# A change to a kernel

A Trainium2 kernel in raw Bass. Each change is traced through the code before it is run; then its result is given, and at the end why.

## The inputs

From the reference program:

~~~python
kernel_name = 'mk_gnn_resnorm_d4_gnn_r32_ae50f5'
~~~

The reference program's inputs, by name, type and shape:

~~~text
x: float32 [3125, 128]
src: int32 [100000]
dst: int32 [100000]
edge_type_500: int32 [100000]
L0_gnn_rel_emb: float32 [500, 128]
L0_gnn_W_neighbor: float32 [128, 128]
L0_gnn_loop_weight: float32 [128, 128]
L1_gnn_query_kernel: float32 [128, 128]
L1_gnn_query_bias: float32 [128]
L1_gnn_key_kernel: float32 [128, 128]
L1_gnn_key_bias: float32 [128]
L1_gnn_kernel: float32 [128, 128]
L1_gnn_bias: float32 [128]
L2_gnn_weight: float32 [128, 128]
L3_gnn_W1: float32 [128, 128]
L3_gnn_b1: float32 [128]
L3_gnn_W2: float32 [128, 128]
L3_gnn_b2: float32 [128]
~~~

## The kernel

This version passes the check below. Parts that the changes do not touch are left out, as marked.

~~~python
import concourse.bass as bass
from concourse import mybir
from contextlib import ExitStack
F32, BF16, F16, I32 = mybir.dt.float32, mybir.dt.bfloat16, mybir.dt.float16, mybir.dt.int32
ALU = mybir.AluOpType
ACT = mybir.ActivationFunctionType
AX = mybir.AxisListType
ds = bass.ds
N = 3125
E = 100000
D = 128
P = 128
NREL = 500
SB = -(-N // P)
TB = -(-NREL // P)
CW = 448
NC = -(-N // CW)
NP = NC * CW
# ... lines 19 to 31 left out
class Steps:
# ... lines 33 to 37 left out
    def done_here(self):
        self.n += 1
        self.eng.sem_inc(self.sem, 1)
# ... lines 41 to 45 left out
def hold(eng, sem, value, passed):
    eng.wait_ge(sem, value)
    eng.sem_inc(passed, 1)
class Mem:
    pass
def allocate(nc, ctx):
# ... lines 52 to 56 left out
    m.passed = ctx.enter_context(nc.semaphore("passed"))
    m.minus_half = sb("minus_half", [P, SB + NRB], F32)
    m.ps = ctx.enter_context(nc.psum_tensor("ps", [P, 8, 512], F32))
    m.bank = [m.ps[:, i, :] for i in range(8)]
    return m
def edge_tables(nc, m, src, dst, typ, base_d, t):
    with ExitStack() as ctx:
# ... lines 64 to 87 left out
        turned = ctx.enter_context(nc.semaphore("tables_turned"))
# ... lines 89 to 128 left out
        def _(v):
# ... lines 130 to 151 left out
            for j in range(14):
                k, h = j // 2, j % 2
                n = 4 * TG if h == 0 else 3 * TG
                v.wait_ge(turned, j + 1)
# ... lines 156 to 161 left out
            v.wait_ge(turned, 15)
# ... lines 163 to 166 left out
        def _(pe):
            pe.wait_ge(idr, 1)
            pe.wait_ge(ready, 1)
            for j in range(14):
# ... lines 171 to 173 left out
                for g in range(4 if h == 0 else 3):
                    last = nc.tensor.transpose(m.bank[j % 6][:, g * TG:(g + 1) * TG], fl[:, k, 4 * h + g, :],
                                               m.ident[0:TG, 0:TG])
                last.then_inc(turned, 1)
            nc.tensor.transpose(m.bank[7][0:1, 0:TG], worst[:, 0:1], m.ident[0:TG, 0:TG]).then_inc(turned, 1)
def count_edges(nc, m, t):
    with ExitStack() as ctx:
        sb = lambda name, shape, dt: ctx.enter_context(nc.sbuf_tensor(name, shape, dt))
        widths = (W * SB, W * TB, P, P)
        hot = [[sb(f"hot{k}{h}", [P, U, n], BF16) for h in range(2)] for k, n in enumerate(widths)]
        names = ("hot_ready mm_done bank_free src_added any_keys any_hot any_used any_summed any_copied").split()
        (hot_ready, mm_done, bank_free, src_added, any_keys, any_hot, any_used, any_summed, any_copied) = \
            (ctx.enter_context(nc.semaphore(n)) for n in names)
        block = ctx.enter_context(nc.Block())
# ... lines 188 to 193 stand in the diff
            v.sem_inc(src_added, 1)
            def one_hots(r, h, ready):
                for k in range(4):
                    n = widths[k]
                    last = v.tensor_tensor(hot[k][h][:, :, :],
                                           t.iota[:, 0:n].unsqueeze(1).to_broadcast([P, U, n]),
                                           t.key[k][:, ds(U * r, U)].unsqueeze(2).to_broadcast([P, U, n]),
                                           op=ALU.is_equal)
                last.then_inc(ready, 1)
            def add(r, h):
                _, base = nc.values_load_multi_w_load_instructions(
                    t.base[0:1, ds(U * r, U)], engines=(mybir.EngineType.DVE,), min_val=0, max_val=N - 1,
                    skip_runtime_bounds_check_because="minima of node numbers")
                for u in range(U):
# ... lines 208 to 227 left out
            with v.Else():
                FAR = 10000.0
                v.sem_inc(any_used, 2)
                with v.Fori(0, NW) as w:
# ... lines 232 to 248 left out
                    v.tensor_copy(t.rt[:, :, ds(w * W, W)],
                                  m.bank[1][:, 0:W * TB].rearrange("p (b d) -> p b d", d=W)).then_inc(any_copied, 1)
        @block.tensor
        def _(pe):
            bad = pe.value_load(t.bad[0:1, 0:1], min_val=0, max_val=1)
            with pe.If(bad == 0):
                with pe.Fori(0, NU // 2) as i:
                    for h in range(2):
                        r = 2 * i + h
                        pe.wait_ge(hot_ready, r + 1)
                        for u in range(U):
                            pe.wait_ge(bank_free, U * r + u + 1)
                            nc.tensor.matmul(m.bank[U * h + u][:, 0:W * SB], hot[2][h][:, u, :],
                                             hot[0][h][:, u, :], start=True, stop=True)
                            nc.tensor.matmul(m.bank[U * h + u][:, W * SB:W * (SB + TB)], hot[3][h][:, u, :],
# ... lines 264 to 270 stand in the diff
                            for u in range(U):
                                start, stop = first and h + u == 0, final and h == 1 and u == U - 1
                                nc.tensor.matmul(m.bank[0][:, 0:W * SB], hot[2][h][:, u, :],
                                                 hot[0][h][:, u, :], start=start, stop=stop)
                                last = nc.tensor.matmul(m.bank[1][:, 0:W * TB], hot[3][h][:, u, :],
                                                        hot[1][h][:, u, :], start=start, stop=stop)
                            last.then_inc(any_used, 1)
                    pair(0, True, False)
                    with pe.Fori(1, NU // 2 - 1) as i:
                        pair(i, False, False)
                    pair(NU // 2 - 1, False, True)
                    pe.sem_inc(any_summed, 1)
def chunk_rows(a, c):
    return a[ds(c * CW, CW), :].rearrange("(j p) f -> p j f", p=RB)
# ... lines 285 to 289 left out
def load_and_split(nc, m, tag, rows, scale, parts):
    with ExitStack() as ctx:
        x = ctx.enter_context(nc.sbuf_tensor(f"{tag}_split_x", [P, SB, D], F32))
        loaded = ctx.enter_context(nc.semaphore(f"{tag}_all_loaded"))
        step = ctx.enter_context(nc.semaphore(f"{tag}_split_step"))
# ... lines 295 to 299 left out
        def _(v):
            s = Steps(v, step)
            v.wait_ge(loaded, 16)
            if scale is not None:
                s.link(v.tensor_tensor(x[:, :, :], x[:, :, :], scale[:, :].unsqueeze(2).to_broadcast([P, SB, D]),
                                       op=ALU.mult))
            split3(v, s, [q[:, :, :] for q in parts], x[:, :, :])
def relation_sums(nc, m, t, rel, aggr_d):
    with ExitStack() as ctx:
        sb = lambda name, shape, dt: ctx.enter_context(nc.sbuf_tensor(name, shape, dt))
        x = sb("rel_x", [P, TB, D], F32)
        parts = [sb(f"rel_part{k}", [P, TB, D], BF16) for k in range(3)]
        out = sb("rel_out", [P, CW], F32)
        loaded = ctx.enter_context(nc.semaphore("rel_loaded"))
        zeroed = ctx.enter_context(nc.semaphore("rel_zeroed"))
        step = ctx.enter_context(nc.semaphore("rel_step"))
        split = ctx.enter_context(nc.semaphore("rel_split"))
# ... lines 317 to 336 stand in the diff
            split3(v, s, [q[:, :, :] for q in parts], x[:, :, :])
# ... lines 338 to 350 stand in the diff
                                                t.rt[:, b, ds(c * CW, CW)],
                                                start=k + b == 0, stop=k == 2 and b == TB - 1)
                last.then_inc(summed, 1)
def degrees(nc, m, deg_d):
    with ExitStack() as ctx:
        sb = lambda name, shape, dt: ctx.enter_context(nc.sbuf_tensor(name, shape, dt))
        ones = sb("deg_ones", [P, 1], BF16)
        row = sb("deg_row", [1, ND], F32)
        junk = sb("deg_junk", [P, NP], BF16)
        outdeg = sb("out_deg", [P, SB], F32)
        rowed = ctx.enter_context(nc.semaphore("deg_rowed"))
        oned = ctx.enter_context(nc.semaphore("deg_oned"))
        summed = ctx.enter_context(nc.semaphore("deg_summed"))
        stored = ctx.enter_context(nc.semaphore("deg_stored"))
# ... lines 365 to 369 left out
        def _(sp):
            sp.wait_ge(rowed, NC + 2)
# ... lines 372 to 379 left out
        def _(pe):
            pe.wait_ge(oned, 1)
            with pe.Fori(0, NC) as c:
# ... lines 383 to 400 left out
        def _(v):
            v.memset(ones[:, :], 1.0).then_inc(oned, 1)
            v.memset(row[:, :], 0.0).then_inc(rowed, 1)
            v.wait_ge(rowed, 1)
            with v.Fori(0, NC) as c:
# ... lines 406 to 414 left out
def layer_norm(v, s, m, y, o, st, mv, sd, normed, rooted, c):
# ... lines 416 to 421 left out
    last.then_inc(normed, 1)
    v.wait_ge(rooted, 2 * c + 2)
# ... lines 424 to 427 left out
def inverse_roots(pool, m, mv, sd, normed, rooted, c):
    pool.wait_ge(normed, c + 1)
    pool.tensor_tensor(sd[:, :], mv[:, :, 1], m.eps[0:RB, :], op=ALU.add).then_inc(rooted, 1)
    pool.wait_ge(rooted, 2 * c + 1)
    pool.tensor_tensor(sd[:, :], sd[:, :], m.minus_half[0:RB, 0:RPC], op=ALU.pow).then_inc(rooted, 1)
def store_rows(sp, out, o, c, stored):
    if out.shape[0] >= NP or not isinstance(c, int) or c < NC - 1:
        sp.dma_start(chunk_rows(out, c), o[:, :, :]).then_inc(stored, 16)
        return 16
    full = (N - c * CW) // RB
    at = c * CW + full * RB
    sp.dma_start(out[c * CW:at, :].rearrange("(j p) f -> p j f", p=RB), o[:, 0:full, :]).then_inc(stored, 16)
    sp.dma_start(out[at:N, :], o[0:N - at, full, :]).then_inc(stored, 16)
    return 32
def graph_conv(nc, m, tag, parts, weight, post, out, residual=None, bias=None, loop_weight=None, aggr_d=None,
               relu=False, norm=True):
    with ExitStack() as ctx:
        sb = lambda name, shape, dt: ctx.enter_context(nc.sbuf_tensor(f"{tag}_{name}", shape, dt))
        w = sb("w", [P, D], F32)
        wl = sb("wl", [P, D], F32)
        bb = sb("bias", [RB, D], F32)
        aggt = sb("aggt", [P, CW], F32)
        aggr = sb("aggr", [P, CW], F32)
        xr = sb("xr", [RB, RPC, D], F32)
        xt = sb("xt", [P, CW], F32)
        y = sb("y", [RB, RPC, D], F32)
        o = sb("o", [RB, RPC, D], F32)
        st = sb("st", [RB, RPC, 6], F32)
# ... lines 456 to 471 stand in the diff
            if bias is not None:
# ... lines 473 to 490 stand in the diff
                    for b in range(SB):
                        last = nc.tensor.matmul(bank_agg[:, 0:CW], parts[k][:, b, :], m.at[:, b, ds(c * CW, CW)],
                                                start=k + b == 0, stop=k == 2 and b == SB - 1)
                last.then_inc(summed, 1)
                if loop_weight is not None:
                    pe.wait_ge(rows_loaded, 16 * nl * (c + 1))
                    for j in range(RPC):
# ... lines 498 to 509 stand in the diff
                last.then_inc(mixed, 1)
        @block.scalar
        def _(act):
# ... lines 513 to 523 stand in the diff
            if norm:
                with pool.Fori(0, NC) as c:
# ... lines 526 to 539 stand in the diff
                if bias is not None:
                    s.link(v.tensor_tensor(y[:, :, :], y[:, :, :], bb[:, :].unsqueeze(1).to_broadcast(flat),
                                           op=ALU.add))
                if loop_weight is not None:
                    s.link(v.tensor_tensor(y[:, :, :], y[:, :, :],
                                           bank_loop[0:RB, :].rearrange("p (j f) -> p j f", f=D), op=ALU.add))
                if relu:
                    s.link(v.tensor_single_scalar(y[:, :, :], y[:, :, :], 0.0, op=ALU.max))
                if residual is not None:
                    v.wait_ge(rows_loaded, 16 * nl * (c + 1))
# ... lines 550 to 556 stand in the diff
                    v.tensor_copy(o[:, :, :], y[:, :, :]).then_inc(finished, 1)
                return s.n
            v.wait_ge(w_loaded, 16 * nw)
            n = 1 + (bias is not None) + (loop_weight is not None) + relu + (residual is not None) + \
                (RPC + 1 if norm else 0)
            with v.Fori(0, NC) as c:
                s = Steps(v, step, n * c)
                assert body(c, s) == n
HEADS = 8
HD = D // HEADS
NX = 6
KS = NX * HD
KM = KS + 3
Q_PIECES = (0, 1, 0, 1, 2, 0)
K_PIECES = (0, 0, 1, 1, 0, 2)
VW = 32
DG = 5
NDG = SB // DG
def add_loops(nc, m, tag, sign):
    with ExitStack() as ctx:
        block = ctx.enter_context(nc.Block())
        @block.vector
        def _(v):
            for b in range(SB):
                a = m.at[:, b, b * P:(b + 1) * P]
                v.tensor_tensor(a, a, m.identb[:, :], op=ALU.add if sign > 0 else ALU.subtract)
def turn_counts(nc, m, ad):
    with ExitStack() as ctx:
        rows = [ctx.enter_context(nc.sbuf_tensor(f"turn_rows{h}", [P, ND], BF16)) for h in range(2)]
# ... lines 586 to 598 stand in the diff
                                                start=True, stop=True)
                    last.then_inc(turned, 1)
        def copy_out(half, copy, wait, i, h):
            wait(turned, 2 * i + 1 + half)
            lo, n = ((0, first), (first, second))[half]
            full = n // 4
            copy(rows[h][:, lo * P:(lo + 4 * full) * P].rearrange("p (k n) -> p k n", n=512),
                 m.ps[:, 4 * half:4 * half + full, :], n % 4 == 0)
            if n % 4:
                copy(rows[h][:, (lo + 4 * full) * P:(lo + n) * P],
# ... lines 609 to 620 stand in the diff
                body(2 * k + 1, 1, k)
# ... lines 622 to 633 stand in the diff
                body(2 * k + 1, 1, k)
# ... lines 635 to 650 stand in the diff
        w = sb("w", [P, 3, D], F32)
        b2 = sb("b2", [P, 2], F32)
        xr = sb("xr", [RB, RPC, D], F32)
        xt = sb("xt", [P, CW], F32)
        qk = [sb(f"qk{k}", [P, CW], F32) for k in range(2)]
        pieces = [sb(f"pieces{k}", [P, 3, CW], BF16) for k in range(2)]
        vals = sb("vals", [RB, RPC, HEADS, VW], F32)
# ... lines 658 to 672 stand in the diff
                sp.dma_start(b2[:, k:k + 1], a.rearrange("(p a) -> p a", a=1)).then_inc(w_loaded, 16)
            sp.wait_ge(oned, 1)
            for h in range(HEADS):
                sp.dma_start(ks[KS:KM, h, :], onesb[:, :]).then_inc(padded, 16)
            for a in (qs, ks):
# ... lines 678 to 697 stand in the diff
                for j in range(RPC):
                    last = nc.tensor.transpose(m.bank[0][:, j * RB:(j + 1) * RB], xr[:, j, :], m.ident[0:RB, 0:RB])
# ... lines 700 to 727 stand in the diff
            v.memset(vals[:, :, :, HD + 1:VW], 0.0)
            v.memset(vals[:, :, :, HD:HD + 1], 1.0).then_inc(vset, 1)
# ... lines 730 to 744 stand in the diff
def score_maxima(nc, m, qs, ks):
    with ExitStack() as ctx:
        sb = lambda name, shape, dt: ctx.enter_context(nc.sbuf_tensor("max_" + name, shape, dt))
        HH = HEADS // 2
        mall = sb("mall", [P, SB, HEADS], F32)
        with ExitStack() as c2:
            sb2 = lambda name, shape, dt: c2.enter_context(nc.sbuf_tensor("max_" + name, shape, dt))
            kk = sb2("keys", [KS, HH, NP], BF16)
            q = [sb2(f"q{i}", [KS, HH, P], BF16) for i in range(2)]
            mask = sb2("mask", [P, NC, CW], BF16)
            junk = [sb2(f"junk{i}", [P, 4 - i, CW], BF16) for i in range(2)]
            mx = sb2("mx", [P, HH, 2], F32)
            names = "keys_loaded q_used scored maxed masked stepped".split()
            sems = {n: c2.enter_context(nc.semaphore("max_" + n)) for n in names}
            keys_loaded, q_used, scored, maxed, masked, stepped = (sems[n] for n in names)
            block = c2.enter_context(nc.Block())
            q_loaded = [c2.enter_context(nc.semaphore(f"max_q_loaded{i}")) for i in range(2)]
            banks = (slice(0, 4), slice(4, NC))
            per = 2 * HH
            @block.sync
            def _(sp):
# ... lines 766 to 776 stand in the diff
                    with sp.Fori(0, SB // 2) as i:
                        load(2 * i + 1, (at + 1) % 2, at + 2 * i)
                        load(2 * i + 2, at % 2, at + 2 * i + 1)
            @block.tensor
            def _(pe):
                for hh in range(2):
                    at = hh * SB
                    def scores(b, slot, uses):
                        r = at + b
                        pe.wait_ge(q_loaded[slot], 16 * uses)
                        for h in range(HH):
                            for part in range(2):
                                pe.wait_ge(maxed, per * r + 2 * h + part + 1)
                                for k in range(4 - part):
                                    last = nc.tensor.matmul(m.bank[4 * part + k][:, 0:CW], q[slot][:, h, :],
                                                            kk[:, h, (4 * part + k) * CW:(4 * part + k + 1) * CW],
                                                            start=True, stop=True)
                                last.then_inc(scored, 1)
                    pe.wait_ge(keys_loaded, 16 * (hh + 1))
                    scores(0, at % 2, at // 2 + 1)
                    with pe.Fori(0, SB // 2) as i:
                        scores(2 * i + 1, (at + 1) % 2, (at + 1) // 2 + 1 + i)
# ... lines 799 to 804 stand in the diff
                    at = hh * SB
                    with v.Fori(0, SB) as b:
                        r = at + b
                        v.tensor_single_scalar(mask[:, :, :],
                                               m.at[:, ds(b, 1), 0:NP].rearrange("p a (k n) -> p (a k) n", n=CW),
                                               1.0, op=ALU.min).then_inc(masked, 1)
                        v.wait_ge(masked, r + 1)
                        for h in range(HH):
                            for part in range(2):
                                v.wait_ge(scored, per * r + 2 * h + part + 1)
                                hold(v, maxed, per * r + 2 * h + part + 1, m.passed)
                                v.tensor_tensor_reduce(
                                    out=junk[part][:, :, :],
                                    in0=m.ps[:, banks[part], 0:CW], in1=mask[:, banks[part], :], scale=1.0, scalar=0.0, op0=ALU.mult, op1=ALU.max, accum_out=mx[:, h, part:part + 1])\
                                 .then_inc(maxed, 1)
# ... lines 820 to 826 stand in the diff
            rows = sb2("rows", [3 * HEADS, ND], BF16)
            step = c2.enter_context(nc.semaphore("neg_step"))
            split = c2.enter_context(nc.semaphore("neg_split"))
            turned = c2.enter_context(nc.semaphore("neg_turned"))
            rowed = c2.enter_context(nc.semaphore("neg_rowed"))
            stored = c2.enter_context(nc.semaphore("neg_stored"))
            block = c2.enter_context(nc.Block())
            @block.vector
            def _(v):
                s = Steps(v, step)
                s.link(v.tensor_single_scalar(mall[:, :, :], mall[:, :, :], -1.0, op=ALU.mult))
                split3(v, s, [pcs[:, :, k, :] for k in range(3)], mall[:, :, :])
                v.memset(rows[0:1, 0:1], 0.0).then_inc(split, 1)
                v.wait_ge(split, 1)
                v.wait_ge(turned, 1)
# ... lines 842 to 844 left out
            def _(pe):
                pe.wait_ge(split, 1)
# ... lines 847 to 849 left out
                last.then_inc(turned, 1)
# ... lines 851 to 856 left out
def attend(nc, m, x1, qs, ks, vd, ad, bias, out):
    with ExitStack() as ctx:
        sb = lambda name, shape, dt: ctx.enter_context(nc.sbuf_tensor("att_" + name, shape, dt))
        q = sb("q", [KM, HEADS, CW], BF16)
        k = [sb(f"k{i}", [KM, HEADS, P], BF16) for i in range(DG)]
        vv = [sb(f"v{i}", [P, HEADS, VW], F32) for i in range(DG)]
        a = [sb(f"a{i}", [P, CW], BF16) for i in range(DG)]
        e = [sb(f"e{i}", [P, 2, CW], F32) for i in range(2)]
        p = [sb(f"p{i}", [P, 2, CW], F32) for i in range(2)]
        acc = e[0]
        bb = sb("bias", [RB, D], F32)
        xr = sb("xr", [RB, RPC, D], F32)
        y = sb("y", [RB, RPC, D], F32)
        o = sb("o", [RB, RPC, D], F32)
        rden = sb("rden", [RB, 2, RPC, HEADS // 2], F32)
        st = sb("st", [RB, RPC, 6], F32)
# ... lines 873 to 882 stand in the diff
        PB = SB * HP
        E0, W0, S0 = 2, 2, DG * HP
# ... lines 885 to 891 stand in the diff
                        hold(sp, summed, HP * ((c * NDG + g) * DG + i + 1), m.passed)
                        row = (g * DG + i) * P
                        sp.dma_start(k[i][:, :, :], ks[:, :, ds(row, P)]).then_inc(slot_loaded[i], 16)
                        sp.dma_start(a[i][:, :], ad[ds(row, P), ds(c * CW, CW)]).then_inc(slot_loaded[i], 16)
                        sp.dma_start(vv[i][:, :, :], vd[ds(row, P), :].rearrange("p (h w) -> p h w", w=VW))\
# ... lines 897 to 912 stand in the diff
                    pe.wait_ge(exped, n - 1 + E0)
                    for z in range(2):
                        last = nc.tensor.matmul(m.bank[2 * (h % 2) + z][:, 0:CW], k[i][:, 2 * h + z, :],
                                                q[:, 2 * h + z, :], start=True, stop=True)
                    last.then_inc(scored, 1)
                def sums(n, i, h, start, stop):
                    pe.wait_ge(weighed, n + 1 + W0)
                    for z in range(2):
                        head = 2 * h + z
                        at = VW * (head % 4)
                        last = nc.tensor.matmul(m.bank[4 + head // 4][at:at + VW, 0:CW],
                                                vv[i][:, head, :], p[h % 2][:, z, :], start=start, stop=stop)
                    last.then_inc(summed, 1)
                def group(g, first, final):
# ... lines 927 to 943 left out
                        last = nc.tensor.transpose(m.bank[6 + z][0:RB, j * P:(j + 1) * P],
                                                   acc[:, z, j * RB:(j + 1) * RB], m.ident[:, :])
                last.then_inc(turned, 1)
        @block.scalar
        def _(act):
            act.sem_inc(exped, E0)
            with act.Fori(0, NC) as c:
                with act.Fori(0, SB) as d:
                    for h in range(HP):
                        n = (c * SB + d) * HP + h
                        act.wait_ge(scored, n + 1)
                        act.wait_ge(weighed, n - 1 + W0)
                        nc.scalar.activation(e[h % 2][:, :, :], m.ps[:, 2 * (h % 2):2 * (h % 2) + 2, 0:CW],
# ... lines 957 to 962 stand in the diff
            with v.Fori(0, NC) as c:
                with v.Fori(0, NDG) as g:
                    for i in range(DG):
                        v.wait_ge(slot_loaded[i], 48 * (c * NDG + g + 1))
                        for h in range(HP):
                            n = ((c * NDG + g) * DG + i) * HP + h
                            v.wait_ge(exped, n + 1 + E0)
                            v.wait_ge(summed, n - 1 + S0)
                            v.scalar_tensor_tensor(p[h % 2][:, :, :], e[h % 2][:, :, :], 1.0,
                                                   a[i][:, :].unsqueeze(1).to_broadcast([P, 2, CW]),
                                                   op0=ALU.min, op1=ALU.mult).then_inc(weighed, 1)
                s = Steps(v, step, (6 + RPC + 1) * c)
# ... lines 975 to 981 stand in the diff
                s.wait()
                half = D // 2
                for z in range(2):
                    s.done(v.tensor_tensor(y[:, :, z * half:(z + 1) * half].rearrange("p j (h f) -> p j h f", f=HD),
                                           sums[z][:, :, :, 0:HD],
                                           rden[:, z, :, :].unsqueeze(3).to_broadcast([RB, RPC, HEADS // 2, HD]),
                                           op=ALU.mult))
                v.wait_ge(x_loaded, 16 * (c + 1))
# ... lines 990 to 996 stand in the diff
    with ExitStack() as ctx:
        zeros = ctx.enter_context(nc.sbuf_tensor("pad_zeros", [ND - N, D], F32))
        zeroed = ctx.enter_context(nc.semaphore("pad_zeroed"))
        stored = ctx.enter_context(nc.semaphore("pad_stored"))
        block = ctx.enter_context(nc.Block())
        @block.vector
        def _(v):
            v.memset(zeros[:, :], 0.0).then_inc(zeroed, 1)
        @block.sync
        def _(sp):
            sp.dma_start(x_pad[0:N, :], x).then_inc(stored, 16)
            sp.wait_ge(zeroed, 1)
            sp.dma_start(x_pad[N:ND, :], zeros[:, :]).then_inc(stored, 16)
# ... lines 1010 to 1078 left out
~~~

## The check

Each version is built for the chip and then run in the instruction-level simulator with its race detector on. The run must end, and the outputs must be finite and agree with the reference within bounds. A version can fail by a data race, a semaphore race, a deadlock, NaN or inf, wrong values, a read of memory that it has not written, or a refusal by the build. The simulator fills memory that was never written with NaN and refuses most reads of bytes that still belong to an earlier tile.

## Change 1, to the kernel above

~~~diff
--- before.py
+++ after.py
@@ -188,6 +188,7 @@
         NW = -(-N // W)
         @block.vector
         def _(v):
+            v.sem_inc(any_copied, 1)
             v.memset(m.at[:, :, :].bitcast(F32), 0.0).then_inc(bank_free, 2 * U - 1)
             v.memset(t.rt[:, :, :].bitcast(F32), 0.0).then_inc(bank_free, 1)
             v.wait_ge(bank_free, 2 * U)
@@ -264,7 +265,7 @@
                                              hot[1][h][:, u, :], start=True, stop=True).then_inc(mm_done, 1)
             with pe.Else():
                 with pe.Fori(0, NW) as w:
-                    pe.wait_ge(any_copied, w)
+                    pe.wait_ge(any_copied, 1 + w)
                     def pair(i, first, final):
                         for h in range(2):
                             pe.wait_ge(any_hot, NU * w + 2 * i + h + 1)
@@ -317,20 +318,24 @@
         summed = ctx.enter_context(nc.semaphore("rel_summed"))
         copied = ctx.enter_context(nc.semaphore("rel_copied"))
         stored = ctx.enter_context(nc.semaphore("rel_stored"))
+        out_free = ctx.enter_context(nc.semaphore("rel_out_free"))
         block = ctx.enter_context(nc.Block())
         full = NREL // P
         @block.sync
         def _(sp):
+            sp.sem_inc(out_free, 1)
             sp.wait_ge(zeroed, 1)
             sp.dma_start(x[:, 0:full, :], rel[0:full * P, :].rearrange("(b p) f -> p b f", p=P))\
               .then_inc(loaded, 16)
             sp.dma_start(x[0:NREL - full * P, full, :], rel[full * P:NREL, :]).then_inc(loaded, 16)
             with sp.Fori(0, NC) as c:
-                hold(sp, copied, c + 1, m.passed)
+                hold(sp, copied, 1 + c + 1, m.passed)
                 sp.dma_start(aggr_d[:, ds(c * CW, CW)], out[:, :]).then_inc(stored, 16)
-            sp.wait_ge(stored, 16 * NC)
+                hold(sp, stored, 16 * (c + 1), m.passed)
+                sp.sem_inc(out_free, 1)
         @block.vector
         def _(v):
+            v.sem_inc(copied, 1)
             s = Steps(v, step)
             v.memset(x[:, :, :], 0.0).then_inc(zeroed, 1)
             v.wait_ge(loaded, 32)
@@ -338,13 +343,13 @@
             v.memset(out[:, 0:1], 0.0).then_inc(split, 1)
             with v.Fori(0, NC) as c:
                 v.wait_ge(summed, c + 1)
-                v.wait_ge(stored, 16 * c)
+                v.wait_ge(out_free, c + 1)
                 v.tensor_copy(out[:, :], m.bank[0][:, 0:CW]).then_inc(copied, 1)
         @block.tensor
         def _(pe):
             pe.wait_ge(split, 1)
             with pe.Fori(0, NC) as c:
-                pe.wait_ge(copied, c)
+                pe.wait_ge(copied, 1 + c)
                 for k in range(3):
                     for b in range(TB):
                         last = nc.tensor.matmul(m.bank[0][:, 0:CW], parts[k][:, b, :],
@@ -456,16 +461,17 @@
         mv = sb("mv", [RB, RPC, 2], F32)
         sd = sb("sd", [RB, RPC], F32)
         names = ("w_loaded rows_loaded rows_used summed aggt_ready turned xt_ready mixed step "
-                 "normed rooted finished stored").split()
+                 "normed rooted finished stored out_free").split()
         sems = {n: ctx.enter_context(nc.semaphore(f"{tag}_{n}")) for n in names}
         (w_loaded, rows_loaded, rows_used, summed, aggt_ready, turned, xt_ready, mixed, step,
-         normed, rooted, finished, stored) = (sems[n] for n in names)
+         normed, rooted, finished, stored, out_free) = (sems[n] for n in names)
         block = ctx.enter_context(nc.Block())
         nw = 1 + (bias is not None) + (loop_weight is not None)
         nl = (residual is not None) + (aggr_d is not None)
         bank_agg, bank_t, bank_rows, bank_loop = m.bank[0:4]
         @block.sync
         def _(sp):
+            sp.sem_inc(out_free, 1)
             sp.dma_start(w[:, :], weight).then_inc(w_loaded, 16)
             if loop_weight is not None:
                 sp.dma_start(wl[:, :], loop_weight).then_inc(w_loaded, 16)
@@ -473,18 +479,21 @@
                 sp.dma_start(bb[:, :], bias.unsqueeze(0).to_broadcast([RB, D])).then_inc(w_loaded, 16)
             def body(c):
                 if nl:
-                    hold(sp, rows_used, c, m.passed)
+                    hold(sp, rows_used, 1 + c, m.passed)
                 if residual is not None:
                     sp.dma_start(xr[:, :, :], chunk_rows(residual, c)).then_inc(rows_loaded, 16)
                 if aggr_d is not None:
                     sp.dma_start(aggr[:, :], aggr_d[:, ds(c * CW, CW)]).then_inc(rows_loaded, 16)
-                hold(sp, finished, c + 1, m.passed)
-                return store_rows(sp, out, o, c, stored)
+                hold(sp, finished, 1 + c + 1, m.passed)
+                n = store_rows(sp, out, o, c, stored)
+                sp.wait_ge(stored, 16 * c + n)
+                sp.sem_inc(out_free, 1)
             with sp.Fori(0, NC - 1) as c:
                 body(c)
-            sp.wait_ge(stored, 16 * (NC - 1) + body(NC - 1))
+            body(NC - 1)
         @block.tensor
         def _(pe):
+            pe.sem_inc(mixed, 1)
             pe.wait_ge(w_loaded, 16 * nw)
             with pe.Fori(0, NC) as c:
                 for k in range(3):
@@ -498,12 +507,12 @@
                         last = nc.tensor.transpose(bank_t[:, j * RB:(j + 1) * RB], xr[:, j, :], m.ident[0:RB, 0:RB])
                     last.then_inc(turned, 1)
                     pe.wait_ge(xt_ready, c + 1)
-                    pe.wait_ge(finished, c)
+                    pe.wait_ge(finished, 1 + c)
                     for j in range(RPC):
                         nc.tensor.matmul(bank_loop[0:RB, j * D:(j + 1) * D], xt[:, j * RB:(j + 1) * RB], wl[:, :],
                                          start=True, stop=True)
                 pe.wait_ge(aggt_ready, c + 1)
-                pe.wait_ge(finished, c)
+                pe.wait_ge(finished, 1 + c)
                 for j in range(RPC):
                     last = nc.tensor.matmul(bank_rows[0:RB, j * D:(j + 1) * D], aggt[:, j * RB:(j + 1) * RB],
                                             w[:, :], start=True, stop=True)
@@ -513,11 +522,11 @@
             with act.Fori(0, NC) as c:
                 if aggr_d is None:
                     act.wait_ge(summed, c + 1)
-                    act.wait_ge(mixed, c)
+                    act.wait_ge(mixed, 1 + c)
                     nc.scalar.activation(aggt[:, :], bank_agg[:, 0:CW], ACT.Copy).then_inc(aggt_ready, 1)
                 if loop_weight is not None:
                     act.wait_ge(turned, c + 1)
-                    act.wait_ge(mixed, c)
+                    act.wait_ge(mixed, 1 + c)
                     nc.scalar.activation(xt[:, :], bank_t[:, 0:CW], ACT.Copy).then_inc(xt_ready, 1)
         @block.gpsimd
         def _(pool):
@@ -526,14 +535,16 @@
                     inverse_roots(pool, m, mv, sd, normed, rooted, c)
         @block.vector
         def _(v):
+            v.sem_inc(finished, 1)
+            v.sem_inc(rows_used, 1)
             flat = [RB, RPC, D]
             def body(c, s):
                 if aggr_d is not None:
                     v.wait_ge(summed, c + 1)
                     v.wait_ge(rows_loaded, 16 * nl * (c + 1))
-                    v.wait_ge(mixed, c)
+                    v.wait_ge(mixed, 1 + c)
                     v.tensor_tensor(aggt[:, :], aggr[:, :], bank_agg[:, 0:CW], op=ALU.add).then_inc(aggt_ready, 1)
-                v.wait_ge(mixed, c + 1)
+                v.wait_ge(mixed, 1 + c + 1)
                 rows = bank_rows[0:RB, :].rearrange("p (j f) -> p j f", f=D)
                 s.link(v.tensor_tensor(y[:, :, :], rows, post[:, ds(c * RPC, RPC)].unsqueeze(2).to_broadcast(flat),
                                        op=ALU.mult))
@@ -550,7 +561,7 @@
                     s.link(v.tensor_tensor(y[:, :, :], y[:, :, :], xr[:, :, :], op=ALU.add))
                 if nl:
                     v.sem_inc(rows_used, 1)
-                v.wait_ge(stored, 16 * c)
+                v.wait_ge(out_free, c + 1)
                 if norm:
                     layer_norm(v, s, m, y, o, st, mv, sd, normed, rooted, c).then_inc(finished, 1)
                 else:
@@ -586,13 +597,14 @@
         turned = ctx.enter_context(nc.semaphore("turn_turned"))
         evac = [ctx.enter_context(nc.semaphore(f"turn_evac{h}")) for h in range(2)]
         stored = [ctx.enter_context(nc.semaphore(f"turn_stored{h}")) for h in range(2)]
+        rows_free = [ctx.enter_context(nc.semaphore(f"turn_rows_free{h}")) for h in range(2)]
         block = ctx.enter_context(nc.Block())
         first, second = 16, SB - 16
         @block.tensor
         def _(pe):
             with pe.Fori(0, SB) as i:
                 for half, (lo, n) in enumerate(((0, first), (first, second))):
-                    pe.wait_ge(evac[half], i)
+                    pe.wait_ge(evac[half], i + 1)
                     for b in range(n):
                         last = nc.tensor.matmul(m.bank[4 * half + b // 4][:, (b % 4) * P:(b % 4 + 1) * P],
                                                 m.at[:, lo + b, ds(i * P, P)], m.identb[:, :],
@@ -609,12 +621,13 @@
                      m.ps[:, 4 * half + full, 0:(n % 4) * P], True)
         @block.scalar
         def _(act):
+            act.sem_inc(evac[0], 1)
             def copy(out, in_, last):
                 ins = nc.scalar.activation(out, in_, ACT.Copy)
                 if last:
                     ins.then_inc(evac[0], 1)
             def body(i, h, uses):
-                act.wait_ge(stored[h], 16 * uses)
+                act.wait_ge(rows_free[h], uses + 1)
                 copy_out(0, copy, act.wait_ge, i, h)
             body(0, 0, 0)
             with act.Fori(0, SB // 2) as k:
@@ -622,12 +635,13 @@
                 body(2 * k + 2, 0, k + 1)
         @block.vector
         def _(v):
+            v.sem_inc(evac[1], 1)
             def copy(out, in_, last):
                 ins = v.tensor_copy(out, in_)
                 if last:
                     ins.then_inc(evac[1], 1)
             def body(i, h, uses):
-                v.wait_ge(stored[h], 16 * uses)
+                v.wait_ge(rows_free[h], uses + 1)
                 copy_out(1, copy, v.wait_ge, i, h)
             body(0, 0, 0)
             with v.Fori(0, SB // 2) as k:
@@ -635,16 +649,18 @@
                 body(2 * k + 2, 0, k + 1)
         @block.sync
         def _(sp):
-            def body(i, h):
-                hold(sp, evac[0], i + 1, m.passed)
-                hold(sp, evac[1], i + 1, m.passed)
+            sp.sem_inc(rows_free[0], 1)
+            sp.sem_inc(rows_free[1], 1)
+            def body(i, h, uses):
+                hold(sp, evac[0], 1 + i + 1, m.passed)
+                hold(sp, evac[1], 1 + i + 1, m.passed)
                 sp.dma_start(ad[ds(i * P, P), :], rows[h][:, 0:NP]).then_inc(stored[h], 16)
-            body(0, 0)
+                hold(sp, stored[h], 16 * uses, m.passed)
+                sp.sem_inc(rows_free[h], 1)
+            body(0, 0, 1)
             with sp.Fori(0, SB // 2) as k:
-                body(2 * k + 1, 1)
-                body(2 * k + 2, 0)
-            sp.wait_ge(stored[0], 16 * (SB // 2 + 1))
-            sp.wait_ge(stored[1], 16 * (SB // 2))
+                body(2 * k + 1, 1, k + 1)
+                body(2 * k + 2, 0, k + 2)
 def project(nc, m, x1, wq, bq, wk, bk, wv, qs, ks, vd):
     with ExitStack() as ctx:
         sb = lambda name, shape, dt: ctx.enter_context(nc.sbuf_tensor("prj_" + name, shape, dt))
@@ -658,15 +674,16 @@
         onesb = sb("onesb", [3, ND], BF16)
         zeros = sb("zeros", [P, HEADS, ND - NP], BF16)
         zerov = sb("zerov", [ND - NP, HEADS * VW], F32)
-        names = "w_loaded rows_loaded turned xt_ready made relued step split valued stored vset oned padded".split()
+        names = "w_loaded rows_loaded turned xt_ready made relued step split valued stored vset oned padded out_free".split()
         sems = {n: ctx.enter_context(nc.semaphore("prj_" + n)) for n in names}
         w_loaded, rows_loaded, turned, xt_ready, made, relued, step, split, valued, stored, vset, oned, \
-            padded = \
+            padded, out_free = \
             (sems[n] for n in names)
         block = ctx.enter_context(nc.Block())
         per = 2 * NX + 1
         @block.sync
         def _(sp):
+            sp.sem_inc(out_free, 1)
             for k, a in enumerate((wq, wk, wv)):
                 sp.dma_start(w[:, k, :], a).then_inc(w_loaded, 16)
             for k, a in enumerate((bq, bk)):
@@ -678,20 +695,23 @@
                 sp.dma_start(a[0:KS, :, NP:ND], zeros[0:KS, :, :]).then_inc(padded, 16)
             sp.dma_start(vd[NP:ND, :], zerov[:, :]).then_inc(padded, 16)
             with sp.Fori(0, NC) as c:
-                hold(sp, turned, c, m.passed)
+                hold(sp, turned, 1 + c, m.passed)
                 sp.dma_start(xr[:, :, :], chunk_rows(x1, c)).then_inc(rows_loaded, 16)
-                hold(sp, valued, c + 1, m.passed)
+                hold(sp, valued, 1 + c + 1, m.passed)
                 sp.dma_start(vd[ds(c * CW, CW), :].rearrange("(j p) f -> p j f", p=RB),
                              vals[:, :, :, :].rearrange("p j h w -> p j (h w)")).then_inc(stored, 16)
-                hold(sp, split, 2 * (c + 1), m.passed)
+                hold(sp, split, 1 + 2 * (c + 1), m.passed)
                 for k, (pcs, a) in enumerate(((Q_PIECES, qs), (K_PIECES, ks))):
                     for g in range(NX):
                         sp.dma_start(a[g * HD:(g + 1) * HD, :, ds(c * CW, CW)].rearrange("r h n -> h r n"),
                                      pieces[k][:, pcs[g], :]).then_inc(stored, 16)
-            sp.wait_ge(stored, 16 * per * NC)
+                hold(sp, stored, 16 * per * (c + 1), m.passed)
+                sp.sem_inc(out_free, 1)
             sp.wait_ge(padded, 16 * (3 + HEADS))
         @block.tensor
         def _(pe):
+            pe.sem_inc(turned, 1)
+            pe.sem_inc(made, 1)
             pe.wait_ge(w_loaded, 80)
             with pe.Fori(0, NC) as c:
                 pe.wait_ge(rows_loaded, 16 * (c + 1))
@@ -700,28 +720,31 @@
                 last.then_inc(turned, 1)
                 pe.wait_ge(xt_ready, c + 1)
                 for k in range(2):
-                    pe.wait_ge(relued, 2 * c)
+                    pe.wait_ge(relued, 1 + 2 * c)
                     nc.tensor.matmul(m.bank[1 + k][:, 0:CW], w[:, k, :], xt[:, :], start=True, stop=True)\
                       .then_inc(made, 1)
-                pe.wait_ge(valued, c)
+                pe.wait_ge(valued, 1 + c)
                 for j in range(RPC):
                     last = nc.tensor.matmul(m.bank[3][0:RB, j * D:(j + 1) * D], xt[:, j * RB:(j + 1) * RB],
                                             w[:, 2, :], start=True, stop=True)
                 last.then_inc(made, 1)
         @block.scalar
         def _(act):
+            act.sem_inc(relued, 1)
             act.wait_ge(w_loaded, 80)
             with act.Fori(0, NC) as c:
-                act.wait_ge(turned, c + 1)
-                act.wait_ge(made, 3 * c)
+                act.wait_ge(turned, 1 + c + 1)
+                act.wait_ge(made, 1 + 3 * c)
                 nc.scalar.activation(xt[:, :], m.bank[0][:, 0:CW], ACT.Copy).then_inc(xt_ready, 1)
-                act.wait_ge(split, 2 * c)
+                act.wait_ge(split, 1 + 2 * c)
                 for k in range(2):
-                    act.wait_ge(made, 3 * c + k + 1)
+                    act.wait_ge(made, 1 + 3 * c + k + 1)
                     nc.scalar.activation(qk[k][:, :], m.bank[1 + k][:, 0:CW], ACT.Relu, bias=b2[:, k:k + 1])\
                       .then_inc(relued, 1)
         @block.vector
         def _(v):
+            v.sem_inc(valued, 1)
+            v.sem_inc(split, 1)
             v.memset(zeros[:, :, :], 0.0)
             v.memset(zerov[:, :], 0.0)
             v.memset(onesb[:, :], 1.0).then_inc(oned, 1)
@@ -730,15 +753,15 @@
             v.wait_ge(vset, 1)
             with v.Fori(0, NC) as c:
                 s = Steps(v, step, 6 * c)
-                v.wait_ge(stored, 16 * per * c)
+                v.wait_ge(out_free, c + 1)
                 for k in range(2):
-                    v.wait_ge(relued, 2 * c + k + 1)
+                    v.wait_ge(relued, 1 + 2 * c + k + 1)
                     s.link(v.tensor_copy(pieces[k][:, 0, :], qk[k][:, :]))
                     s.link(v.tensor_tensor(qk[k][:, :], qk[k][:, :], pieces[k][:, 0, :], op=ALU.subtract))
                     s.link(v.tensor_copy(pieces[k][:, 1, :], qk[k][:, :]))
                     v.tensor_tensor(pieces[k][:, 2, :], qk[k][:, :], pieces[k][:, 1, :], op=ALU.subtract)\
                      .then_inc(split, 1)
-                v.wait_ge(made, 3 * c + 3)
+                v.wait_ge(made, 1 + 3 * c + 3)
                 v.tensor_copy(vals[:, :, :, 0:HD],
                               m.bank[3][0:RB, :].rearrange("p (j h f) -> p j h f", j=RPC, h=HEADS))\
                  .then_inc(valued, 1)
@@ -766,11 +789,11 @@
                 for hh in range(2):
                     at = hh * SB
                     if hh:
-                        sp.wait_ge(q_used, SB)
+                        sp.wait_ge(q_used, SB + 1)
                     sp.dma_start(kk[:, :, :], ks[0:KS, hh * HH:(hh + 1) * HH, 0:NP]).then_inc(keys_loaded, 16)
                     def load(b, slot, used):
                         if used is not None:
-                            hold(sp, q_used, used, m.passed)
+                            hold(sp, q_used, used + 1, m.passed)
                         sp.dma_start(q[slot][:, :, :], qs[0:KS, hh * HH:(hh + 1) * HH, ds(b * P, P)])\
                           .then_inc(q_loaded[slot], 16)
                     load(0, at % 2, None if hh == 0 else at - 1)
@@ -799,6 +822,7 @@
                         scores(2 * i + 2, at % 2, (at + 2) // 2 + 1 + i)
             @block.vector
             def _(v):
+                v.sem_inc(q_used, 1)
                 v.memset(mx[:, :, :], 0.0).then_inc(maxed, 2)
                 v.wait_ge(maxed, 2)
                 for hh in range(2):
@@ -820,7 +844,7 @@
                         v.wait_ge(maxed, per * (r + 1) + 2)
                         v.tensor_tensor(mall[:, ds(b, 1), hh * HH:(hh + 1) * HH].rearrange("p a h -> p (a h)"),
                                         mx[:, :, 0], mx[:, :, 1], op=ALU.max).then_inc(q_used, 1)
-                        v.wait_ge(q_used, r + 1)
+                        v.wait_ge(q_used, r + 2)
         with ExitStack() as c2:
             sb2 = lambda name, shape, dt: c2.enter_context(nc.sbuf_tensor("neg_" + name, shape, dt))
             pcs = sb2("pieces", [P, SB, 3, HEADS], BF16)
@@ -873,10 +897,10 @@
         mv = sb("mv", [RB, RPC, 2], F32)
         sd = sb("sd", [RB, RPC], F32)
         names = ("b_loaded q_loaded x_loaded scored exped weighed summed acc_ready turned step "
-                 "normed rooted finished stored").split()
+                 "normed rooted finished stored out_free").split()
         sems = {n: ctx.enter_context(nc.semaphore("att_" + n)) for n in names}
         (b_loaded, q_loaded, x_loaded, scored, exped, weighed, summed, acc_ready, turned, step,
-         normed, rooted, finished, stored) = (sems[n] for n in names)
+         normed, rooted, finished, stored, out_free) = (sems[n] for n in names)
         slot_loaded = [ctx.enter_context(nc.semaphore(f"att_slot{i}")) for i in range(DG)]
         block = ctx.enter_context(nc.Block())
         HP = HEADS // 2
@@ -885,7 +909,7 @@
         @block.sync
         def _(sp):
             with sp.Fori(0, NC) as c:
-                hold(sp, turned, c, m.passed)
+                hold(sp, turned, 1 + c, m.passed)
                 sp.dma_start(q[:, :, :], qs[:, :, ds(c * CW, CW)]).then_inc(q_loaded, 16)
                 with sp.Fori(0, NDG) as g:
                     for i in range(DG):
@@ -897,16 +921,19 @@
                           .then_inc(slot_loaded[i], 16)
         @block.gpsimd
         def _(pool):
+            pool.sem_inc(out_free, 1)
             pool.dma_start(bb[:, :], bias.unsqueeze(0).to_broadcast([RB, D])).then_inc(b_loaded, 16)
             with pool.Fori(0, NC) as c:
-                hold(pool, finished, c, m.passed)
+                hold(pool, finished, 1 + c, m.passed)
                 pool.dma_start(xr[:, :, :], chunk_rows(x1, c)).then_inc(x_loaded, 16)
                 inverse_roots(pool, m, mv, sd, normed, rooted, c)
-                hold(pool, finished, c + 1, m.passed)
+                hold(pool, finished, 1 + c + 1, m.passed)
                 pool.dma_start(chunk_rows(out, c), o[:, :, :]).then_inc(stored, 16)
-            pool.wait_ge(stored, 16 * NC)
+                hold(pool, stored, 16 * (c + 1), m.passed)
+                pool.sem_inc(out_free, 1)
         @block.tensor
         def _(pe):
+            pe.sem_inc(turned, 1)
             with pe.Fori(0, NC) as c:
                 pe.wait_ge(q_loaded, 16 * (c + 1))
                 def scores(n, i, h):
@@ -957,6 +984,7 @@
                                              ACT.Exp).then_inc(exped, 1)
         @block.vector
         def _(v):
+            v.sem_inc(finished, 1)
             v.sem_inc(weighed, W0)
             v.sem_inc(summed, S0)
             v.wait_ge(b_loaded, 16)
@@ -975,7 +1003,7 @@
                 v.wait_ge(summed, PB * (c + 1) + S0)
                 v.wait_ge(weighed, PB * (c + 1) + W0)
                 v.tensor_copy(acc[:, :, :], m.ps[:, 4:6, 0:CW]).then_inc(acc_ready, 1)
-                v.wait_ge(turned, c + 1)
+                v.wait_ge(turned, 1 + c + 1)
                 sums = [m.bank[6 + z][0:RB, :].rearrange("p (j h w) -> p j h w", j=RPC, w=VW) for z in range(2)]
                 for z in range(2):
                     s.done(v.reciprocal(rden[:, z, :, :], sums[z][:, :, :, HD]))
@@ -990,7 +1018,7 @@
                 s.link(v.tensor_tensor(xr[:, :, :], xr[:, :, :], bb[:, :].unsqueeze(1).to_broadcast([RB, RPC, D]),
                                        op=ALU.add))
                 s.link(v.tensor_tensor(y[:, :, :], y[:, :, :], xr[:, :, :], op=ALU.add))
-                v.wait_ge(stored, 16 * c)
+                v.wait_ge(out_free, c + 1)
                 layer_norm(v, s, m, y, o, st, mv, sd, normed, rooted, c).then_inc(finished, 1)
                 assert s.n == 6 + RPC + 1
 def pad_input(nc, m, x, x_pad, states):
~~~

### Trace

1. Hunks in order.
   - count_edges: DVE pre-increments `any_copied`; the PE wait becomes 1+w.
   - relation_sums: new `out_free`, `copied` biased by 1, buffer `out`, bank 0.
   - graph_conv: new `out_free`; `mixed`, `finished` and `rows_used` biased; buffers `o`, `xr`, `aggr`, `aggt`, `xt`, banks 0-3.
   - turn_counts: new `rows_free[h]`, `evac` biased, `body` gains `uses`; buffers `rows`, banks 0-7.
   - project: new `out_free`; `turned`, `made`, `relued`, `valued` and `split` biased; buffers `pieces`, `vals`.
   - score_maxima: `q_used` biased, buffers `q` and `kk`.
   - attend: new `out_free`, `turned` and `finished` biased, buffers `o`, `xr`, `q`.
   - Constants: SB=25, NC=7, NP=3136.

2. count_edges. `v.sem_inc(any_copied, 1)` stands outside the branch and precedes every DVE wait. The shown increment is one per w, on the `t.rt` copy. At w=0 PE needs 1 and has it. At w=1 PE needs 2, which takes the first copy. This equals the old condition. Lines 232-248 are left out; the printed lines show no other wait on this name.

3. relation_sums. Is `out` overwritten while a store reads it?
   - c=0: DVE needs `out_free`>=1, given by SP's first instruction. The copy lifts `copied` to 2. SP holds for 1+0+1=2, stores, holds `stored`>=16, then sets `out_free` to 2.
   - c=1: DVE needs 2, so the first store has landed.
   - c=6: SP holds `stored`>=112, all seven stores, so the removed final wait is covered.
   - PE waits `copied`>=1+c before refilling bank 0: 1 at c=0, 2 at c=1, after the copy out. PE waits on nothing of SP's store directly, and each store needs only the copy of its own trip, so there is no cycle.

4. graph_conv stores. `body` takes n=16 in the loop, since c is not an int there, and waits 16c+16: 16 at c=0, 96 at c=5. For the static c=6, n is 16 or 32. With 32 the wait is 128 = 96+32, both last DMAs in full. The Trainium skill's page on DMA says only the full count shows that all data landed when DMAs share a semaphore; each wait here asks for the total of everything issued, so no partial mix can pass it. `sem_inc(out_free, 1)` follows on the same sequencer after that wait. DVE at c needs c+1: the initial 1 plus c finished bodies.

5. graph_conv biases, every printed wait.
   - `mixed`: PE's `sem_inc` comes before its loop, then one increment per c. ACT waits 1+c twice, DVE 1+c before writing `aggt`, and 1+c+1 before reading `bank_rows`. At c=0 the last is 2, so it cannot be met by the bias alone.
   - `finished`: DVE pre-increments; PE waits 1+c in both places; SP waits 2 at c=0 and 8 at c=6. The total is 1+7=8, which just reaches.
   - `rows_used`: DVE adds 1, then one per body when `nl`. SP holds 1+c: 1, 2, ..., 7. The increment follows the same linked additions as before.
   - Is the trailing `sem_inc` a completion hazard? The PSUM page warns that a sequencer increment does not prove an engine instruction finished. The new seeds vouch for no engine work, and each new `out_free` increment after a store follows an explicit wait on `stored`.

6. Can graph_conv lock up now that SP waits for the store before the next load? SP at c=0 waits only on its own DMA, which needs no further engine. Then `rows_used`>=2 is already met, because DVE incremented it before `finished`. DVE at c=1 waits `rows_loaded`, issued next. The chain moves on.

7. turn_counts.
   - SP `body(0,0,1)`: `evac` both >=2, store, `stored[0]`>=16, `rows_free[0]`=2.
   - k=0: `body(1,1,1)` gives `stored[1]`>=16 and `rows_free[1]`=2; `body(2,0,2)` gives `stored[0]`>=32 and `rows_free[0]`=3.
   - k=11: `stored[1]`>=192 and `stored[0]`>=208; these equal the two removed tail waits (16*12, 16*13).
   - Copiers: i=1 needs `rows_free[1]`>=1, seeded. i=2 (uses 1) needs `rows_free[0]`>=2, set after store 0. i=24 (uses 12) needs 13: 1 + store 0 + 11 loop trips (k=0..10) = 13. Exact.
   - PE waits `evac[half]`>=i+1, and 25 increments over a seed of 1 meet SP's last hold, 26. Half 0 has n=16, so its single copy increments; half 1 has n=9, so only the tail copy increments. One each per i.

8. project. PE seeds `turned` and `made` before `w_loaded`; ACT seeds `relued`; DVE seeds `valued` and `split`.
   - c=0: SP holds `turned`>=1, loads. PE transposes, `turned`=2; ACT waits 2 and `made`>=1. PE then makes `made`=2 and 3, and ACT waits 2 and 3. PE waits `valued`>=1, and `made`=4; DVE waits 4. DVE waits `relued` 2 and 3. SP waits `valued`>=2 and `split`>=3.
   - c=6: `made` ends at 22 = 1+18+3; `split` at 15 = 1+14; `relued` at 15.
   - `per`=13: one `vd` store and twelve piece stores. SP holds 208(c+1), 1456 at the end. DVE at c=1 needs `out_free`>=2, after 208. Both `pieces` and `vals` are protected.
   - Does SP's early `oned` wait block DVE? No: DVE raises `oned` before any wait, and SP seeds `out_free` first.

9. score_maxima. DVE seeds `q_used`=1, and after r waits r+2: seed plus r+1 updates. SP's pass-two wait is 26 = 1+25, so all keys are used before `kk` is rewritten. Loads hold used+1. For hh=0, i=0, slot 1 needs 1. For hh=1, the first load has used=24 and needs 25, weaker than the 26 already held. No printed wait on `q_used` kept its old value.

10. attend.
   - SP holds `turned`>=1+c before `q` is rewritten; DVE needs c+2 before reading banks 6 and 7.
   - Pool holds `finished` 1 at c=0, then 2, stores, holds `stored`>=16 and raises `out_free` to 2. DVE at c=1 needs 2. At c=6 Pool holds 112, covering the removed tail wait.
   - Could Pool's wait starve `inverse_roots`? Pool reaches it at c after the previous store; DVE's `normed` at c comes after `out_free`>=c+1, which Pool raised earlier. No cycle.
   - Lines 927-943 are left out, so PE's waits there are unseen.

11. Can different increments meet one wait? For each biased semaphore, seed and later increments come from a single engine, the seed first in its stream: `mixed`/`turned`/`made` PE, `relued`/`evac[0]` ACT, `any_copied`/`finished`/`rows_used`/`valued`/`split`/`copied`/`evac[1]`/`q_used` DVE. `out_free` is raised only by SP, or only by Pool in attend; `rows_free` only by SP. Sums such as `1 + c` match the existing `at + b` form. Every new name is allocated inside its own stack.

12. Weighing. No printed wait is off by one, and each removed tail wait has an equal replacement. The riskiest new ordering is DVE overwriting `rows`, `o` or `vals` on the word of SP's or Pool's increment; it is closed by holds such as `hold(sp, stored, 16 * per * (c + 1), m.passed)` directly before `sp.sem_inc(out_free, 1)`. The forecast is a pass, with small doubt from the unseen lines.

Verdict before the run: it passes the check (chance of passing: 91 in 100).

### Result

The version passed the check.

## Why change 1 passed

A near version failed with a data race:

~~~text
PsumBankConflict: PSUM bank conflict (core 0): PE WRITE(ps) and the earlier Activation READ(ps) both use PSUM bank 0, partitions 0-31, and nothing orders them: the earlier instruction is Activation instruction #33 and engine PE is only synchronized with Activation instructions through #32.
Prior Instruction I-1976 : ACT Activation wait:S[turn_turned]>=1 out=[dt.bfloat16@turn_rows0_set:[[3200, 128], [1, 2048]]] in=[dt.float32@ps_set:[[4096, 128], [1, 2048]], 0, 1, 0] func=ActivationFunctionType.Copy  update:S[turn_evac0]++1
[cut]
~~~

From that version to this one:

~~~diff
--- before.py
+++ after.py
@@ -605,5 +605,5 @@
             with pe.Fori(0, SB) as i:
                 for half, (lo, n) in enumerate(((0, first), (first, second))):
-                    pe.wait_ge(evac[half], i)
+                    pe.wait_ge(evac[half], i + 1)
                     for b in range(n):
                         last = nc.tensor.matmul(m.bank[4 * half + b // 4][:, (b % 4) * P:(b % 4 + 1) * P],
~~~

The easiest place to break was `turn_counts`. ACT and DVE each seed one count (`act.sem_inc(evac[0], 1)`, `v.sem_inc(evac[1], 1)`), so every waiter must ask for one more. PE refills the banks behind `pe.wait_ge(evac[half], i + 1)`. At i=0 the seed meets it. At i=1 it needs 2, which takes the seed plus the increment on the copy of trip 0, so ACT has finished reading banks 0-3.

The near version kept `pe.wait_ge(evac[half], i)`. At i=1 it needed 1, and the seed alone met that. PE could then write bank 0 while the first ACT copy was reading it. The message names this pair: a PE write to bank 0 against ACT instruction #33 (I-1976), whose `wait:S[turn_turned]>=1` marks the first copy. PE was synchronised only through #32.

Half 1 had the same shortfall against DVE, though the message does not name that pair. Before the change, `evac` had no seed and waiting for `i` was right.

The deciding count comes from the code. The PSUM skill page adds that two engines on one bank and quadrant collide, and the message reports that conflict. The other shifted waits and the `out_free` and `rows_free` waits also balance.

The trace in hindsight. The forecast was right. Step 7 decided it: "PE waits `evac[half]`>=i+1", with 25 increments over a seed of 1 and one increment per half per trip. It did not spell out that i=1 then needs the copy of trip 0.

Step 1 is false in one place: for `turn_counts` it lists "banks 0-7". Half 0 has 16 blocks in banks 0-3 and half 1 has 9 blocks in banks 4-6, so bank 7 is unused.

The other counts recompute as written, among them 26, 192, 208, 112, 22, 15 and 1456. Steps 2 and 10 touched left-out lines (232-248 and 927-943). The pass settles those doubts only for the paths that the simulated run took, not for an arm of the `If` that it did not take, nor for the chip.

To carry over. When a semaphore gets an initial increment, check that every wait on it rises by the same amount, and test trip 1: a wait left at `i` is met by the seed before the first PSUM copy-out is done.
